# A change to a kernel

A Trainium2 kernel in raw Bass. Each change is traced through the code before it is run; then its result is given, and at the end why.

## The inputs

From the reference program:

~~~python
kernel_name = 'mk_gnn_ffn_d1_gnn_r8_a689a7'
~~~

The reference program's inputs, by name, type and shape:

~~~text
x: float32 [6250, 256]
src: int32 [100000]
dst: int32 [100000]
edge_attr_64: float32 [100000, 64]
edge_weight: float32 [100000]
L0_gnn_Wq: float32 [256, 256]
L0_gnn_bq: float32 [256]
L0_gnn_Wk: float32 [256, 256]
L0_gnn_bk: float32 [256]
L0_gnn_Wv: float32 [256, 256]
L0_gnn_bv: float32 [256]
L0_gnn_We: float32 [64, 32]
L0_gnn_be: float32 [32]
L0_gnn_Wo: float32 [256, 256]
L0_gnn_bo: float32 [256]
L0_gnn_ln1_g: float32 [256]
L0_gnn_ln1_b: float32 [256]
L0_gnn_ln2_g: float32 [256]
L0_gnn_ln2_b: float32 [256]
L0_gnn_W1: float32 [256, 1024]
L0_gnn_b1: float32 [1024]
L0_gnn_W2: float32 [1024, 256]
L0_gnn_b2: float32 [256]
L0_gnn_alpha: float32 [1]
L0_gnn_beta: float32 [1]
L0_ffn_Wg: float32 [256, 8]
L0_ffn_bg: float32 [8]
L0_ffn_W1: float32 [8, 256, 512]
L0_ffn_b1: float32 [8, 512]
L0_ffn_W2: float32 [8, 512, 256]
L0_ffn_b2: float32 [8, 256]
~~~

## The kernel

This version passes the check below. Parts that the changes do not touch are left out, as marked.

~~~python
import concourse.bass as bass
from concourse import mybir
from contextlib import ExitStack
fp32 = mybir.dt.float32
bf16 = mybir.dt.bfloat16
i32 = mybir.dt.int32
u32 = mybir.dt.uint32
ALU = mybir.AluOpType
ACT = mybir.ActivationFunctionType
AX = mybir.AxisListType
P = 128
NODES, D, HEADS, DH = 6250, 256, 8, 32
EDGES, ED = 100000, 64
FF, EXPERTS, EH = 1024, 8, 512
EPS = 1e-5
STATS_UNROLL = 10
KC = D // P
WINDOWS = 50
# ... lines 19 to 31 left out
OUT_WINDOWS = TOKEN_WINDOWS + 2
TILES = (2 * TOKEN_WINDOWS * P + EXPERTS * (2 * P - 1)) // (2 * P) * 2
PAIRS = (2 * TOKEN_WINDOWS * P + EXPERTS * (2 * P - 1)) // (2 * P)
# ... lines 35 to 38 left out
class Tools:
    def __init__(self, nc, ctx):
        self.nc, self.ctx = nc, ctx
    def sb(self, name, shape, dt=fp32):
        return self.ctx.enter_context(self.nc.sbuf_tensor(name, shape, dt))
    def ps(self, name, shape, dt=fp32):
        return self.ctx.enter_context(self.nc.psum_tensor(name, shape, dt))
    def sem(self, name):
        return self.ctx.enter_context(self.nc.semaphore(name))
def setup_phase(nc, g, a):
    with ExitStack() as ctx:
# ... lines 50 to 80 left out
        tp = [t.ps(f"tp_s{u}", [P, 512]) for u in range(2)]
        loaded, consts, chain = t.sem("su_loaded"), t.sem("su_consts"), t.sem("su_chain")
        gathered, rows_out, rows_in = t.sem("su_gathered"), t.sem("su_rows_out"), t.sem("su_rows_in")
        tiles_known, laid, turned, evac = t.sem("su_tiles"), t.sem("su_laid"), t.sem("su_turned"), t.sem("su_evac")
        keys_out, x_in, stats = t.sem("su_keys_out"), t.sem("su_x_in"), t.sem("su_stats")
        block = ctx.enter_context(nc.Block())
# ... lines 87 to 132 left out
        def _(dve):
            count = [0]
            def link(ins):
                count[0] += 1
                ins.then_inc(chain, 1)
                dve.wait_ge(chain, count[0])
# ... lines 139 to 203 left out
        def _(pe):
            pe.wait_ge(counted, 1)
            nc.tensor.matmul(count_ps[:, 0:TABLE_WINDOWS], ones_p[:], each, start=True, stop=True).then_inc(counts_in, 1)
            pe.wait_ge(laid, 1)
            for c in range(SCOLS):
                if c >= 2:
                    pe.wait_ge(evac, c - 1)
                for n, rows in enumerate((key_g, srcf_g, ew_g)):
                    nc.tensor.transpose(tp[c % 2][:, n * P:(n + 1) * P], rows[:, c, :], g.ident[:]).then_inc(turned, 1)
def variances(nc, link, st, tmp, var_ready):
    me, ve, mo, vo = st[:, :, 1], st[:, :, 2], st[:, :, 4], st[:, :, 5]
    s, d, v = tmp[:, 0, :], tmp[:, 1, :], tmp[:, 2, :]
    link(nc.vector.tensor_tensor(s, me, mo, ALU.add))
    link(nc.vector.tensor_tensor(d, me, mo, ALU.subtract))
    link(nc.vector.tensor_tensor(v, ve, vo, ALU.add))
    link(nc.vector.tensor_scalar(v, v, 1.0 / D, EPS, ALU.mult, ALU.add))
    link(nc.vector.tensor_tensor(d, d, d, ALU.mult))
    nc.vector.scalar_tensor_tensor(v, d, 0.25, v, ALU.mult, ALU.add).then_inc(var_ready, 1)
def scales(nc, link, tmp, mv, mv_ready):
    link(nc.vector.reciprocal(mv[:, 0, :], tmp[:, 2, :]))
    nc.vector.scalar_tensor_tensor(mv[:, 1, :], tmp[:, 0, :], -0.5, mv[:, 0, :],
                                   ALU.mult, ALU.mult).then_inc(mv_ready, 1)
def node_phase(nc, g, a):
    HALF = WINDOWS // 2
    with ExitStack() as ctx:
        t = Tools(nc, ctx)
        xs, st = g.xs, g.st
        tmp = t.sb("tmp", [P, 4, WINDOWS])
# ... lines 232 to 234 left out
        xn = t.sb("xn", [P, 2, D])
        xT = t.sb("xT", [P, 2, KC, P])
        kv = g.spare[:, 0:4 * D].rearrange("p (u c) -> p u c", u=2)
        tp = [t.ps(f"tp_a{u}", [P, 512]) for u in range(2)]
        qk_ps = [t.ps(f"qk_ps{u}", [P, 512]) for u in range(2)]
        v_ps = [t.ps(f"v_ps{u}", [P, 512]) for u in range(2)]
        w_in, chain = t.sem("na_w_in"), t.sem("na_chain")
        var_ready, root_ready, mv_ready = t.sem("na_var"), t.sem("na_root"), t.sem("na_mv")
        xn_ready = t.sem("na_xn")
        xn_turned, xT_ready, qkv_taken = t.sem("na_turned"), t.sem("na_xT"), t.sem("na_taken")
        qkv_ready, zeroed = t.sem("na_qkv"), t.sem("na_zeroed")
        kv_out = [t.sem("na_kv_out0"), t.sem("na_kv_out1")]
        block = ctx.enter_context(nc.Block())
# ... lines 248 to 265 left out
        def _(pool):
            nc.gpsimd.memset(g.q[:, WINDOWS:, :], 0.0).then_inc(zeroed, 1)
            pool.wait_ge(zeroed, 1)
        @block.vector
        def _(dve):
            count = [0]
            def link(ins):
                count[0] += 1
                ins.then_inc(chain, 1)
                dve.wait_ge(chain, count[0])
# ... lines 276 to 306 left out
            def trip(i, last_trip):
                for u in range(2):
                    w = i * 2 + u
                    if not (last_trip and u):
                        gain(w + 1, u + 1)
                    dve.wait_ge(qkv_ready, w + 3)
                    nc.vector.tensor_tensor(g.q[:, bass.ds(w, 1), :].rearrange("p o d -> p (o d)"), qk_ps[u][:, 0:D],
                                            bqkv[:, 0:D], ALU.add)
                    dve.wait_ge(kv_out[u], i * 16 + 16)
                    nc.vector.tensor_tensor(kv[:, u, 0:D], qk_ps[u][:, D:2 * D], bqkv[:, D:2 * D], ALU.add)
                    nc.vector.tensor_tensor(kv[:, u, D:2 * D], v_ps[u][:, 0:D], bqkv[:, 2 * D:3 * D],
                                            ALU.add).then_inc(qkv_taken, 1)
# ... lines 319 to 325 left out
        def _(act):
# ... lines 327 to 331 left out
            def norm(w, u):
                act.wait_ge(xn_turned, w + 1)
                nc.scalar.activation(xn[:, u:u + 1, :], xs[:, bass.ds(w, 1), :], ACT.Identity,
                                     bias=g.mv1[:, 1, bass.ds(w, 1)],
                                     scale=g.mv1[:, 0, bass.ds(w, 1)]).then_inc(xn_ready, 1)
            def trip(i, last_trip):
                for u in range(2):
                    w = i * 2 + u
                    if not last_trip:
                        norm(w + 2, u)
# ... lines 342 to 347 left out
        def _(pe):
            def turn(w, u):
                pe.wait_ge(xn_ready, w + 1)
                pe.wait_ge(xT_ready, w + 1)
                for c in range(KC):
                    last = nc.tensor.transpose(tp[u % 2][:, c * P:(c + 1) * P], xn[:, u % 2, c * P:(c + 1) * P], g.ident[:])
                last.then_inc(xn_turned, 1)
            def trip(i, last_trip):
# ... lines 356 to 379 left out
def gather_rows(nc, pool, table, rows, rows_in, staged, stage, carried):
    with pool.Fori(0, TRIPS) as i:
        for p in range(BODY):
            pool.wait_ge(staged, i * BODY + p + 1)
            pool.sem_inc(carried, 1)
# ... lines 385 to 391 left out
    _, values = nc.values_load_multi_w_load_instructions(
        row[0:1, bass.ds(first, count)], engines=[engine], min_val=0, max_val=most,
        skip_runtime_bounds_check_because="each row is worked out on the chip within these bounds, whatever the data is")
    return values
def score_phase(nc, g, a):
    with ExitStack() as ctx:
# ... lines 398 to 421 left out
        staged, w_in = t.sem("sc_staged"), t.sem("sc_w_in")
        block = ctx.enter_context(nc.Block())
# ... lines 424 to 427 left out
        def _(sp):
            def load_edges(n, p):
                sp.wait_ge(ef_free, n + 1)
                sp.dma_start(rel_row[:, p:p + 1, :], rel_units[:, bass.ds(n, 1), :]).then_inc(rel_in[p], 16)
                tiles = values_of(nc, g.tile_row, mybir.EngineType.SP, n * UNIT, UNIT, EDGE_TILES - 1)
                for s, tile in enumerate(tiles):
                    rows = slice(s % 2 * ED, (s % 2 + 1) * ED)
                    sp.dma_start(ef[rows, p, s // 2, :],
                                 ef_t[bass.ds(tile, 1), :, :].rearrange("o d e -> (o d) e")).then_inc(ef_in[p], 16)
            sp.wait_ge(cleared, 2)
            for s in range(2):
                sp.dma_start(we[s * ED:(s + 1) * ED, s * DH:(s + 1) * DH], a.We).then_inc(w_in, 16)
# ... lines 440 to 448 left out
        def _(pool):
# ... lines 450 to 455 left out
            with pool.Fori(0, TRIPS) as i:
                for p in range(BODY):
# ... lines 458 to 461 left out
                    pool.sem_inc(g.carried, 1)
# ... lines 463 to 467 left out
        def _(dve):
            dve.sem_inc(k_free, BODY)
            for p in range(BODY):
                dve.sem_inc(v_out[p], 16)
            dve.sem_inc(ep_used, 2)
            dve.sem_inc(q_used, 2)
# ... lines 474 to 490 left out
            def trip(i, last_trip):
                for p in range(BODY):
                    n = i * BODY + p
                    more = not (last_trip and p == BODY - 1)
                    if more:
                        add_edges(i, n + 1, p + 1)
                    sum_heads(n, p)
                    if more:
                        times_q(n + 1, p + 1)
# ... lines 500 to 511 left out
        def _(act):
            def select(n, slot):
                act.wait_ge(spread, n + 1)
                nc.scalar.activation(far[:, slot % 2, :], spread_ps[slot % 2][:], ACT.Abs,
                                     bias=minus_p[:]).then_inc(far_ready, 1)
                act.wait_ge(far_ready, n + 3)
                act.wait_ge(q_ready, n + 1)
                nc.scalar.activation(onehotT[:, slot % 2, :, :].rearrange("p s m -> p (s m)"), far[:, slot % 2, :],
                                     ACT.Relu, bias=one_p[:], scale=-1.0).then_inc(hot_ready, 1)
            def stage_rows(n, slot):
                act.wait_ge(ep_used, n - BODY + 3)
                nc.scalar.copy(stage[:, slot % BODY, :], g.src[:, bass.ds(n * UNIT, UNIT)]).then_inc(staged, 1)
# ... lines 524 to 527 left out
            def trip(i, last_trip):
                for p in range(BODY):
                    n = i * BODY + p
                    store_values(i, n, p)
                    if not last_trip:
                        stage_rows(n + BODY, p)
                    if not (last_trip and p == BODY - 1):
                        select(n + 1, p + 1)
# ... lines 536 to 548 left out
        def _(pe):
# ... lines 550 to 561 left out
            def trip(i, last_trip):
# ... lines 563 to 577 left out
            pe.sem_inc(ef_free, BODY)
            pe.sem_inc(far_ready, 2)
            pe.sem_inc(q_ready, 2)
# ... lines 581 to 589 left out
            pe.wait_ge(w_in, 32)
# ... lines 591 to 596 left out
def softmax_phase(nc, g, a):
    with ExitStack() as ctx:
# ... lines 599 to 610 left out
        gap_ready, chain = t.sem("mx_gap"), t.sem("mx_chain")
        weighted, turned, taken = t.sem("mx_weighted"), t.sem("mx_turned"), t.sem("mx_taken")
# ... lines 613 to 615 left out
        block = ctx.enter_context(nc.Block())
# ... lines 617 to 622 left out
        def _(dve):
            count = [0]
            def link(ins):
                count[0] += 1
                ins.then_inc(chain, 1)
                dve.wait_ge(chain, count[0])
# ... lines 629 to 634 left out
            for b in range(BATCHES):
                dve.wait_ge(turned, b + 1)
                nc.vector.tensor_copy(sT_flat[:, b * 512:(b + 1) * 512], tps[b % 2][:]).then_inc(taken, 1)
            dve.wait_ge(taken, BATCHES)
            def sweep(turn, gaps, data, out, last, step):
# ... lines 640 to 643 left out
                dve.wait_ge(row_ready, turn + 1)
                ps = row_ps[0:1, 0:2 * P].rearrange("o (n c h) -> o n h c", n=2, h=HEADS)
# ... lines 646 to 658 left out
                dve.wait_ge(carry_ready, turn + 1)
# ... lines 660 to 676 left out
        def _(act):
            act.wait_ge(ends_ready, 1)
            act.dma_start(gap[0:P - HEADS, CHUNK:CHUNK + 1], gap[HEADS:P, 0:1]).then_inc(gap_ready, 16)
            for b in range(BATCHES):
                if b == 0:
                    act.wait_ge(max_ready, 1)
                nc.scalar.activation(sT_flat[:, b * 512:(b + 1) * 512], sT_flat[:, b * 512:(b + 1) * 512],
                                     ACT.Exp).then_inc(exp_ready, 1)
        @block.tensor
        def _(pe):
            pe.wait_ge(weighted, CHUNKS)
            for b in range(BATCHES):
# ... lines 689 to 692 left out
                last.then_inc(turned, 1)
            for turn in range(2):
                pe.wait_ge(ends_ready, turn + 1)
# ... lines 696 to 698 left out
                pe.wait_ge(shift_ready, turn + 1)
# ... lines 700 to 707 left out
def gather_phase(nc, g, a):
    RING = 4
    LAPS = GROUPS // RING
    with ExitStack() as ctx:
# ... lines 712 to 723 left out
        block = ctx.enter_context(nc.Block())
# ... lines 725 to 728 left out
        def _(sp):
            with sp.Fori(0, LAPS) as i:
                for r in range(RING):
                    j = i * RING + r
                    base = base_of(mybir.EngineType.SP, j)
                    sp.wait_ge(summed, j + 1)
                    sp.dma_start(v[:, r, :, 0:D], v_steps[:, bass.ds(base, UNIT), :]).then_inc(v_in[r], 16)
        @block.scalar
        def _(act):
            act.wait_ge(cleared, 2)
            with act.Fori(0, LAPS) as i:
                for r in range(RING):
                    j = i * RING + r
                    act.wait_ge(placed, j + 1)
                    for s in range(UNIT):
                        nc.scalar.activation(far[:, r % 2, s, :], g.iota_row[:], ACT.Abs, bias=place[:, r, s:s + 1],
                                             scale=-1.0).then_inc(far_ready, 1)
                    act.wait_ge(summed, j + 1)
                    act.wait_ge(far_ready, (j + 1 + RING) * UNIT)
                    nc.scalar.activation(onehot[:, r, :, :], far[:, r % 2, :, :], ACT.Relu,
                                         bias=one_p[:], scale=-1.0).then_inc(selected, 1)
        @block.gpsimd
        def _(pool):
            nc.gpsimd.memset(one_p[:], 1.0).then_inc(cleared, 1)
            pool.sem_inc(far_ready, RING * UNIT)
            with pool.Fori(0, LAPS) as i:
                for r in range(RING):
                    j = i * RING + r
                    base = base_of(mybir.EngineType.Pool, j)
                    pool.wait_ge(far_ready, (j + 1) * UNIT)
                    nc.gpsimd.tensor_tensor(place[:, r, :], g.rel[:, bass.ds(base, UNIT)],
                                            bcast(g.first_key[:, bass.ds(j, 1)], [P, UNIT]), ALU.subtract).then_inc(placed, 1)
                    pool.wait_ge(summed, j + 1)
                    nc.gpsimd.tensor_copy(v[:, r, :, D:ACC], g.scores[:, bass.ds(base, UNIT), :]).then_inc(exp_in, 1)
        @block.vector
        def _(dve):
# ... lines 765 to 782 left out
            nc.vector.memset(g.acc[:], 0.0).then_inc(cleared, 1)
            dve.sem_inc(added, RING)
# ... lines 785 to 791 left out
        def _(pe):
            pe.sem_inc(summed, RING)
            with pe.Fori(0, LAPS) as i:
                for r in range(RING):
                    j = i * RING + r
                    pe.wait_ge(selected, j + 1)
                    pe.wait_ge(weighted, j + 1)
                    pe.wait_ge(added, j + 1)
                    for s in range(UNIT):
                        last = nc.tensor.matmul(sum_ps[r][:, 0:ACC], onehot[:, r, s, :], v[:, r, s, :],
                                                start=(s == 0), stop=(s == UNIT - 1))
                    last.then_inc(summed, 1)
def attention_out_phase(nc, g, a):
    PAIRS_W = WINDOWS // 2
    with ExitStack() as ctx:
# ... lines 807 to 813 left out
        st, tmp = t.sb("st_o", [P, WINDOWS, 6]), t.sb("tmp_o", [P, 3, WINDOWS])
        tp = [t.ps(f"tp_o{u}", [P, 512]) for u in range(2)]
        ps = [t.ps(f"ps_o{u}", [P, 512]) for u in range(2)]
        w_in, x_in = t.sem("ao_w_in"), [t.sem("ao_x_in0"), t.sem("ao_x_in1")]
        chain, attn_ready, turned, attnT_ready = t.sem("ao_chain"), t.sem("ao_attn"), t.sem("ao_turned"), t.sem("ao_attnT")
        bo_ready, with_bo = t.sem("ao_bo"), t.sem("ao_with_bo")
        h0_ready, proj_ready, x1_ready, stats = t.sem("ao_h0"), t.sem("ao_proj"), t.sem("ao_x1"), t.sem("ao_stats")
        ffn_in = t.sem("ao_ffn_in")
        var_ready, root_ready, mv_ready = t.sem("ao_var"), t.sem("ao_root"), t.sem("ao_mv")
        block = ctx.enter_context(nc.Block())
        x_w = a.x.rearrange("(w p) d -> p w d", p=P)
        def pairs(eng, step, tail):
            trips = (PAIRS_W - tail) // 2
            with eng.Fori(0, trips) as i:
# ... lines 828 to 832 left out
        def _(sp):
            def load(n, u, i, more):
                sp.wait_ge(h0_ready, n + 1)
                sp.dma_start(xs[:, u, :, :], x_w[:, bass.ds(n * 2, 2), :]).then_inc(x_in[u], 16)
            sp.dma_start(wo[:], a.Wo.rearrange("(c p) n -> p c n", p=P)).then_inc(w_in, 16)
            sp.dma_start(bo[:, 0, :], bcast(a.bo, [P, D])).then_inc(w_in, 16)
            sp.dma_start(alpha[:], bcast(a.alpha, [P, 1])).then_inc(w_in, 16)
            sp.sem_inc(h0_ready, 2)
            w1, w2, b1, b2, beta, gain, bias = g.ffn_weights
            sp.dma_start(w1[:], a.W1.rearrange("(c p) n -> p c n", p=P)).then_inc(ffn_in, 16)
            sp.dma_start(w2[:], a.W2.rearrange("(c p) n -> p c n", p=P)).then_inc(ffn_in, 16)
            with nc.allow_non_contiguous_dma(reason="short vectors"):
                for into, vector in ((b1, a.b1), (gain, a.ln2_g), (bias, a.ln2_b)):
# ... lines 846 to 853 stand in the diff
                pool.wait_ge(h0_ready, n + 3)
                nc.gpsimd.tensor_tensor(h0[:, u, :, :], h0[:, u, :, :], bcast(bo[:], [P, 2, D]), ALU.add).then_inc(with_bo, 1)
            pool.wait_ge(bo_ready, 1)
            pairs(pool, add_bias, 0)
        @block.vector
        def _(dve):
            count = [0]
            def link(ins):
                count[0] += 1
                ins.then_inc(chain, 1)
                dve.wait_ge(chain, count[0])
            def divide(n, u):
                heads = [P, 2, HEADS, DH]
                o = g.acc[:, bass.ds(n * 2, 2), 0:D].rearrange("p s (h d) -> p s h d", d=DH)
                nc.vector.tensor_tensor(attn[:, u, :, :].rearrange("p s (h d) -> p s h d", d=DH), o,
                                        bcast(rs[:, bass.ds(n * 2, 2), :][:, :, :, None], heads),
                                        ALU.mult).then_inc(attn_ready, 1)
            def finish(n, u, i, more):
                if more:
                    dve.wait_ge(turned, n + 1)
# ... lines 874 to 879 left out
                for s in range(2):
                    nc.vector.bn_stats(st[:, bass.ds(n * 2 + s, 1), :], g.acc[:, bass.ds(n * 2 + s, 1), 0:D]).then_inc(stats, 1)
            dve.sem_inc(x1_ready, 2)
            dve.wait_ge(w_in, 48)
# ... lines 884 to 889 left out
            dve.wait_ge(stats, WINDOWS)
            variances(nc, link, st, tmp, var_ready)
            dve.wait_ge(root_ready, 1)
            scales(nc, link, tmp, g.mv1, mv_ready)
            dve.wait_ge(mv_ready, 1)
        @block.scalar
        def _(act):
            def take_turned(n, u):
                act.wait_ge(turned, n + 1)
                nc.scalar.copy(attnT[:, u, :, :].rearrange("p s d -> p (s d)"), tp[u][:]).then_inc(attnT_ready, 1)
            def normed_x(n, u, i, more):
# ... lines 901 to 904 left out
                for s in range(2):
                    w = n * 2 + s
                    last = nc.scalar.activation(h0[:, u, s, :], xs[:, u, s, :], ACT.Identity, bias=g.mv0[:, 1, bass.ds(w, 1)],
                                                scale=g.mv0[:, 0, bass.ds(w, 1)])
# ... lines 909 to 911 left out
            act.wait_ge(var_ready, 1)
            nc.scalar.activation(tmp[:, 2, :], tmp[:, 2, :], ACT.Sqrt).then_inc(root_ready, 1)
        @block.tensor
        def _(pe):
            def turn(n, u):
                pe.wait_ge(attn_ready, n + 1)
                for s in range(2):
                    for c in range(KC):
                        cols = slice(c * P, (c + 1) * P)
                        last = nc.tensor.transpose(tp[u][:, s * D + c * P:s * D + (c + 1) * P], attn[:, u, s, cols], g.ident[:])
                last.then_inc(turned, 1)
            def project(n, u, i, more):
# ... lines 924 to 927 left out
                for s in range(2):
                    for c in range(KC):
                        last = nc.tensor.matmul(ps[u][:, s * D:(s + 1) * D], attnT[:, u, s, c * P:(c + 1) * P], wo[:, c, :],
                                                start=(c == 0), stop=(c == KC - 1))
                last.then_inc(proj_ready, 1)
            pe.wait_ge(w_in, 48)
            turn(0, 0)
            pairs(pe, project, 1)
def ffn_weights(t):
    FC = FF // P
    return (t.sb("w1_f", [P, KC, FF]), t.sb("w2_f", [P, FC, D]), t.sb("b1_f", [P, FC]), t.sb("b2_f", [P, D]),
            t.sb("beta", [P, 1]), t.sb("gain_f", [P, KC]), t.sb("bias_f", [P, KC]))
def ffn_phase(nc, g, a):
    HALF = WINDOWS // 2
    FC = FF // P
    HR = 4
    with ExitStack() as ctx:
# ... lines 945 to 947 left out
        xn = t.sb("xn_f", [P, 2, D])
        xT = t.sb("xT_f", [P, KC, 2 * P])
# ... lines 950 to 978 stand in the diff
                    last = nc.vector.tensor_scalar(xn[:, s:s + 1, :], g.acc[:, bass.ds(w, 1), 0:D],
                                                   g.mv1[:, 0, bass.ds(w, 1)], g.mv1[:, 1, bass.ds(w, 1)], ALU.mult, ALU.add)
                last.then_inc(xn_ready, 1)
            def gain(n):
                dve.wait_ge(turned, n + 1)
                for c in range(KC):
# ... lines 985 to 995 stand in the diff
                dve.wait_ge(part_ready, i * 2 + 4)
                x1 = g.acc[:, bass.ds(i * 2, 2), 0:D]
                nc.vector.scalar_tensor_tensor(x1, part[:], beta[:], x1, ALU.mult, ALU.add).then_inc(x2_ready, 1)
# ... lines 999 to 1029 stand in the diff
                pe.wait_ge(xn_ready, n + 1)
                for c in range(KC):
                    for s in range(2):
# ... lines 1033 to 1039 stand in the diff
                    for c in range(KC):
                        last = nc.tensor.matmul(h_ps[f % HR][:, 0:2 * P], w1[:, c, f * P:(f + 1) * P], xT[:, c, :],
                                                start=(c == 0), stop=(c == KC - 1))
# ... lines 1043 to 1048 stand in the diff
                        if s == 0 and f % HR == 0:
                            pe.wait_ge(h_act, i * FC + f + 2 * HR)
# ... lines 1051 to 1073 stand in the diff
        total, rank = t.sb("total", [P, EXPERTS, SLOTS_W]), t.sb("rank", [P, EXPERTS, SLOTS_W])
        ran = t.sb("ran", [P, EXPERTS, SLOTS_W])
        ones = t.sb("ones_r", [P, EXPERTS * SLOTS_W])
        before = t.sb("before", [P, P])
        iota_p = t.sb("iota_p_r", [P, 1])
        ends, starts, pairs, pair_ends = (t.sb(name, [P, EXPERTS]) for name in ("ends_r", "starts_r", "pairs_r", "pair_ends"))
        pairs_i = t.sb("pairs_i", [P, EXPERTS], i32)
# ... lines 1081 to 1083 left out
        SETS = SLOTS_W // SET
        tile_i = t.sb("tile_i_r", [P, SLOTS_W], i32)
        tile_f, lane_f = t.sb("tile_f_r", [P, SLOTS_W]), t.sb("lane_f_r", [P, SLOTS_W])
# ... lines 1087 to 1108 stand in the diff
            sp.dma_start(g.w2[:].rearrange("p e c n -> p (e c) n"),
                         a.E2.rearrange("e (c p) n -> p (e c) n", p=P)).then_inc(weights_in, 16)
            with nc.allow_non_contiguous_dma(reason="short vectors"):
                sp.dma_start(g.b1[:], a.eb1.rearrange("e (c p) -> p e c", p=P)).then_inc(weights_in, 16)
            sp.dma_start(g.b2[:].rearrange("p e d -> p (e d)"), bcast(a.eb2, [P, EXPERTS * D])).then_inc(weights_in, 16)
# ... lines 1114 to 1128 stand in the diff
        @block.gpsimd
        def _(pool):
            nc.gpsimd.iota(iota_p[:], [[0, 1]], base=0, channel_multiplier=1,
                           allow_small_or_imprecise_dtypes=True).then_inc(consts, 1)
            nc.gpsimd.memset(ones[:], 1.0).then_inc(consts, 1)
            nc.gpsimd.iota(token[:].rearrange("p (w k) -> p w k", k=2), [[P, W], [0, 2]], base=1, channel_multiplier=1,
                           allow_small_or_imprecise_dtypes=True).then_inc(consts, 1)
# ... lines 1136 to 1158 stand in the diff
            def link(ins):
# ... lines 1160 to 1183 stand in the diff
            by_expert = [P, W, EXPERTS]
            experts = bcast(g.iota_row[:, None, 0:EXPERTS], by_expert)
            link(nc.vector.tensor_tensor(scores, scores, bcast(bg[:, None, :], by_expert), ALU.add))
            for k in range(2):
                link(nc.vector.tensor_reduce(out=best[:], in_=scores, op=ALU.max, axis=AX.X))
                link(nc.vector.tensor_tensor(work[:], scores, bcast(best[:, :, None], by_expert), ALU.is_equal))
                link(nc.vector.scalar_tensor_tensor(work[:], work[:], -float(EXPERTS), experts, ALU.mult, ALU.add))
                link(nc.vector.tensor_reduce(out=chosen[:], in_=work[:], op=ALU.min, axis=AX.X))
                link(nc.vector.scalar_tensor_tensor(work[:], experts, -float(EXPERTS), bcast(chosen[:, :, None], by_expert),
# ... lines 1193 to 1235 left out
            for e in range(EXPERTS):
                link(nc.vector.scalar_tensor_tensor(of_pair[:], g.iota_row[0:1, 0:PAIRS], pair_ends[0:1, e:e + 1],
                                                    of_pair[:], ALU.is_ge, ALU.add))
            link(nc.vector.tensor_scalar(of_pair[:], of_pair[:], float(EXPERTS - 1), None, ALU.min))
            link(nc.vector.tensor_copy(g.expert_row[:], of_pair[:]))
            dve.wait_ge(tokens_sum, SETS)
            sums = token_ps[:, 0:TILES]
            link(nc.vector.scalar_tensor_tensor(spare_row[:], sums, 0.0, spare_row[:], ALU.is_equal, ALU.mult))
            link(nc.vector.scalar_tensor_tensor(spare_row[:], sums, -1.0, spare_row[:], ALU.add, ALU.add))
# ... lines 1245 to 1274 stand in the diff
                for n, weights in enumerate((ones[:, 0:P], before[:])):
                    nc.tensor.matmul(count_ps[2 * h + n][:, 0:HALF_E * SLOTS_W], weights, slots,
                                     start=True, stop=True).then_inc(counted, 1)
            for n in range(SETS):
                pe.wait_ge(hot_tile, n + 1)
                for k in range(SET):
                    pe.wait_ge(hot_lane, n * SET + k + 1)
                    last = nc.tensor.matmul(token_ps[:, 0:TILES], in_lane[:, n % 2, k, :], in_tile[:, n % 2, k, :],
                                            start=(n + k == 0), stop=(n == SETS - 1 and k == SET - 1))
                last.then_inc(tokens_sum, 1)
def expert_phase(nc, g, a):
    HC = EH // P
    RING = 4
    LAST = PAIRS - 1
    with ExitStack() as ctx:
        t = Tools(nc, ctx)
        x = t.sb("x_m", [P, RING, 2, D])
        xT = t.sb("xT_m", [P, 2, KC, 2 * P])
# ... lines 1293 to 1295 left out
        tp = [t.ps(f"tp_m{u}", [P, 512]) for u in range(2)]
        h_ps = [t.ps(f"h_ps_m{f}", [P, 512]) for f in range(HC)]
        y_ps = [t.ps(f"y_ps_m{u}", [P, 512]) for u in range(2)]
        x_in = [t.sem(f"mo_x_in{r}") for r in range(RING)]
        turned, fed, h_ready, h_act = t.sem("mo_turned"), t.sem("mo_fed"), t.sem("mo_h"), t.sem("mo_hact")
        y_ready, res_ready, added, left = t.sem("mo_y"), t.sem("mo_res"), t.sem("mo_added"), t.sem("mo_left")
        block = ctx.enter_context(nc.Block())
# ... lines 1303 to 1305 left out
        def _(pool):
            def gather(n):
                r = n % RING
                if n >= RING:
                    pool.wait_ge(turned, n - RING + 1)
                pool.sem_inc(g.carried, 1)
# ... lines 1312 to 1316 left out
            def add(n):
                if n >= 1:
                    pool.wait_ge(added, n * 32)
                    pool.sem_inc(left, 1)
                pool.wait_ge(res_ready, n + 3)
                pool.sem_inc(g.carried, 1)
# ... lines 1323 to 1327 left out
            pool.sem_inc(left, 2)
# ... lines 1329 to 1336 left out
        def _(dve):
            def feed(n, u, expert):
                dve.wait_ge(turned, n + 1)
                dve.wait_ge(h_ready, n * HC + 1)
                nc.vector.tensor_copy(xT[:, u, :, :].rearrange("p c n -> p (c n)"), tp[u][:])
                nc.vector.tensor_copy(w1[:, u:u + 1, :], g.w1[:, bass.ds(expert, 1), :]).then_inc(fed, 1)
            def take(n, u, expert):
                dve.wait_ge(y_ready, n + 3)
                dve.wait_ge(left, n + 1)
                nc.vector.tensor_tensor(res[:, u, :, :], y_ps[u][:].rearrange("p (s d) -> p s d", s=2),
                                        bcast(g.b2[:, bass.ds(expert, 1), :], [P, 2, D]), ALU.add).then_inc(res_ready, 1)
            dve.sem_inc(fed, 2)
            dve.sem_inc(res_ready, 2)
# ... lines 1350 to 1361 left out
        def _(act):
            def hidden(n, u):
                expert = expert_of(mybir.EngineType.Activation, n)
                act.wait_ge(y_ready, n + 1)
                for f in range(HC):
                    act.wait_ge(h_ready, (n + 2) * HC + f + 1)
                    nc.scalar.activation(hT[:, u, f, :], h_ps[f][:, 0:2 * P], ACT.Gelu,
                                         bias=g.b1[:, bass.ds(expert, 1), f]).then_inc(h_act, 1)
            act.sem_inc(h_act, HC)
            with act.Fori(0, PAIRS // 2) as i:
                for u in range(2):
                    hidden(i * 2 + u, u)
            for n in range(PAIRS // 2 * 2, PAIRS):
                hidden(n, n % 2)
        @block.tensor
        def _(pe):
            def turn(n, r, trip):
                pe.wait_ge(x_in[r], trip * 32 + 32)
                pe.wait_ge(fed, n + 1)
                for c in range(KC):
                    for s in range(2):
                        last = nc.tensor.transpose(tp[r % 2][:, (2 * c + s) * P:(2 * c + s + 1) * P],
                                                   x[:, r, s, c * P:(c + 1) * P], g.ident[:])
                last.then_inc(turned, 1)
            def up(n, u):
                pe.wait_ge(fed, n + 3)
                for f in range(HC):
                    pe.wait_ge(h_act, n * HC + f + 1)
# ... lines 1390 to 1393 left out
            def down(n, u):
                expert = expert_of(mybir.EngineType.PE, n)
                pe.wait_ge(h_act, n * HC + 2 * HC)
# ... lines 1397 to 1403 left out
            pe.sem_inc(y_ready, 2)
            pe.sem_inc(h_ready, 2 * HC)
# ... lines 1406 to 1420 left out
def program(nc, a):
    with ExitStack() as ctx:
# ... lines 1423 to 1425 left out
        g.ident = t.sb("ident", [P, P])
        g.iota_row = t.sb("iota_row", [P, P])
        g.ones = t.sb("ones", [1, P])
        g.mv0, g.mv1, g.mv2 = (t.sb(f"mv{n}", [P, 2, WINDOWS]) for n in range(3))
        g.r1 = t.sb("r1", [P, TABLE_WINDOWS * ACC])
        g.acc = g.r1[:, :].rearrange("p (w c) -> p w c", c=ACC)
        with ExitStack() as edge_ctx:
# ... lines 1433 to 1444 left out
            x_or_keys = t.sb("x_or_keys", [P, max(WINDOWS * D, KEYS + BODY * UNIT * 2 * D)])
            g.xs = x_or_keys[:, 0:WINDOWS * D].rearrange("p (w d) -> p w d", d=D)
            g.spare = x_or_keys[:, WINDOWS * D:]
            g.kv_rows = x_or_keys[:, KEYS:KEYS + BODY * UNIT * 2 * D].rearrange("p (n s c) -> p n s c", n=BODY, s=UNIT)
            g.gap = x_or_keys[:, 0:CHUNK + 1]
            g.st = t.sb("x_stats", [P, WINDOWS, 6])
            setup_phase(nc, g, a)
            g.q = g.r1[:, 0:TABLE_WINDOWS * D].rearrange("p (w d) -> p w d", d=D)
            node_phase(nc, g, a)
            score_phase(nc, g, a)
# ... lines 1455 to 1460 stand in the diff
            ffn_phase(nc, g, a)
        g.token_of = t.sb("token_of", [P, TILES], i32)
        g.expert_row = t.sb("expert_row", [1, PAIRS], i32)
        g.w1 = t.sb("expert_w1", [P, EXPERTS, KC * EH])
        g.w2 = t.sb("expert_w2", [P, EXPERTS, EH // P, D])
        g.b1, g.b2 = t.sb("expert_b1", [P, EXPERTS, EH // P]), t.sb("expert_b2", [P, EXPERTS, D])
# ... lines 1467 to 1470 left out
def kernel(**inputs):
# ... lines 1472 to 1507 left out
    a.xn_d = nc.dram_tensor("xn_table", (OUT_WINDOWS * P, D), fp32, kind="Internal").ap()
# ... lines 1509 to 1513 left out
~~~

## The check

Each version is built for the chip and then run in the instruction-level simulator with its race detector on. The run must end, and the outputs must be finite and agree with the reference within bounds. A version can fail by a data race, a semaphore race, a deadlock, NaN or inf, wrong values, a read of memory that it has not written, or a refusal by the build. The simulator fills memory that was never written with NaN and refuses most reads of bytes that still belong to an earlier tile.

## Change 1, to the kernel above

~~~diff
--- before.py
+++ after.py
@@ -846,8 +846,9 @@
                     sp.dma_start(into[:], vector.rearrange("o (c p) -> p (o c)", p=P)).then_inc(ffn_in, 16)
             sp.dma_start(b2[:], bcast(a.b2, [P, D])).then_inc(ffn_in, 16)
             sp.dma_start(beta[:], bcast(a.beta, [P, 1])).then_inc(ffn_in, 16)
+            sp.dma_start(g.wg[:], a.Wg.rearrange("(c p) n -> p c n", p=P)).then_inc(ffn_in, 16)
             pairs(sp, load, 0)
-            sp.wait_ge(ffn_in, 112)
+            sp.wait_ge(ffn_in, 128)
         @block.gpsimd
         def _(pool):
             def add_bias(n, u, i, more):
@@ -950,29 +951,42 @@
         hT = t.sb("hT", [P, FC, 2 * P])
         part = t.sb("part", [P, 2, D])
         st, tmp = t.sb("st_f", [P, WINDOWS, 6]), t.sb("tmp_f", [P, 3, WINDOWS])
+        xg = t.sb("xg", [P, 2, D])
+        xgT = t.sb("xgT", [P, KC, 2 * P])
         tp = t.ps("tp_f", [P, 512])
+        tpg = t.ps("tp_g", [P, 512])
         h_ps = [t.ps(f"h_ps{u}", [P, 512]) for u in range(HR)]
         y_ps = [t.ps(f"y_ps{u}", [P, 512]) for u in range(2)]
         x_in = t.sem("ff_x_in")
-        chain, xn_ready, turned, xT_ready = t.sem("ff_chain"), t.sem("ff_xn"), t.sem("ff_turned"), t.sem("ff_xT")
+        xn_ready, turned, xT_ready = t.sem("ff_xn"), t.sem("ff_turned"), t.sem("ff_xT")
         h_ready, h_act, y_ready = t.sem("ff_h"), t.sem("ff_h_act"), t.sem("ff_y")
         part_ready, x2_ready, y_done, stats = t.sem("ff_part"), t.sem("ff_x2"), t.sem("ff_ydone"), t.sem("ff_stats")
         var_ready, root_ready, mv_ready = t.sem("ff_var"), t.sem("ff_root"), t.sem("ff_mv")
+        parts, recip = t.sem("ff_parts"), t.sem("ff_recip")
+        xg_ready, xg_turned, xgT_ready, xg_out = t.sem("ff_xg"), t.sem("ff_xg_turned"), t.sem("ff_xgT"), t.sem("ff_xg_out")
+        gate_ready, gs_ready = t.sem("ff_gate"), t.sem("ff_gs")
+        gate_ps = y_ps[0][:, D:D + 2 * EXPERTS]
         block = ctx.enter_context(nc.Block())
         x_w = a.x.rearrange("(w p) d -> p w d", p=P)
+        xn_w = a.xn_d.rearrange("(w p) d -> p w d", p=P)
+        LAST = HALF - 1
         @block.sync
         def _(sp):
-            sp.sem_inc(y_done, 1)
-            with sp.Fori(0, HALF) as i:
+            def load(i):
                 sp.wait_ge(y_done, i + 1)
                 sp.dma_start(xs[:], x_w[:, bass.ds(i * 2, 2), :]).then_inc(x_in, 16)
+            def store(i):
+                sp.wait_ge(xg_ready, i + 1)
+                sp.dma_start(xn_w[:, bass.ds(i * 2, 2), :], xg[:]).then_inc(xg_out, 16)
+            sp.sem_inc(y_done, 1)
+            load(0)
+            with sp.Fori(1, HALF) as i:
+                load(i)
+                store(i - 1)
+            store(LAST)
+            sp.wait_ge(xg_out, HALF * 16)
         @block.vector
         def _(dve):
-            count = [0]
-            def link(ins):
-                count[0] += 1
-                ins.then_inc(chain, 1)
-                dve.wait_ge(chain, count[0])
             def norm(n):
                 for s in range(2):
                     w = n * 2 + s
@@ -985,11 +999,42 @@
                     last = nc.vector.tensor_scalar(xT[:, c, :], tp[:, c * 2 * P:(c + 1) * 2 * P],
                                                    g2[:, c:c + 1], bb2[:, c:c + 1], ALU.mult, ALU.add)
                 last.then_inc(xT_ready, 1)
-            def trip(i, last_trip):
+            def variance(i):
+                two = st[:, bass.ds(i * 2, 2), :]
+                me, ve, mo, vo = two[:, :, 1], two[:, :, 2], two[:, :, 4], two[:, :, 5]
+                s, d, v = (tmp[:, n, bass.ds(i * 2, 2)] for n in range(3))
+                dve.wait_ge(stats, i * 2 + 2)
+                nc.vector.tensor_tensor(s, me, mo, ALU.add).then_inc(parts, 1)
+                nc.vector.tensor_tensor(d, me, mo, ALU.subtract).then_inc(parts, 1)
+                nc.vector.tensor_tensor(v, ve, vo, ALU.add).then_inc(parts, 1)
+                dve.wait_ge(parts, i * 5 + 3)
+                nc.vector.tensor_scalar(v, v, 1.0 / D, EPS, ALU.mult, ALU.add).then_inc(parts, 1)
+                nc.vector.tensor_tensor(d, d, d, ALU.mult).then_inc(parts, 1)
+                dve.wait_ge(parts, i * 5 + 5)
+                nc.vector.scalar_tensor_tensor(v, d, 0.25, v, ALU.mult, ALU.add).then_inc(var_ready, 1)
+            def scale(i):
+                dve.wait_ge(root_ready, i + 1)
+                nc.vector.reciprocal(g.mv2[:, 0, bass.ds(i * 2, 2)], tmp[:, 2, bass.ds(i * 2, 2)]).then_inc(recip, 1)
+                dve.wait_ge(recip, i + 1)
+                nc.vector.scalar_tensor_tensor(g.mv2[:, 1, bass.ds(i * 2, 2)], tmp[:, 0, bass.ds(i * 2, 2)], -0.5,
+                                               g.mv2[:, 0, bass.ds(i * 2, 2)], ALU.mult, ALU.mult).then_inc(mv_ready, 1)
+            def take_xgT(i):
+                dve.wait_ge(xg_turned, i + 1)
+                dve.wait_ge(gate_ready, i + 1)
+                nc.vector.tensor_copy(xgT[:].rearrange("p c n -> p (c n)"), tpg[:]).then_inc(xgT_ready, 1)
+            def take_gates(i):
+                dve.wait_ge(gate_ready, i + 2)
+                nc.vector.tensor_copy(g.gs[:, bass.ds(i * 2, 2), :],
+                                      gate_ps.rearrange("p (s e) -> p s e", s=2)).then_inc(gs_ready, 1)
+            def trip(i, first_trips, last_trip):
                 if not last_trip:
                     dve.wait_ge(turned, i + 1)
                     norm(i + 1)
                     gain(i + 1)
+                if first_trips != 0:
+                    scale(i - 1)
+                if first_trips is None:
+                    take_gates(i - 2)
                 for s in range(2):
                     dve.wait_ge(y_ready, i * 2 + s + 3)
                     nc.vector.tensor_tensor(part[:, s, :], y_ps[s][:, 0:D], b2[:], ALU.add).then_inc(part_ready, 1)
@@ -999,31 +1044,54 @@
                 dve.wait_ge(x2_ready, i + 1)
                 dve.wait_ge(x_in, i * 16 + 16)
                 nc.vector.tensor_tensor(x1, x1, xs[:], ALU.add).then_inc(y_done, 1)
+                if first_trips != 0:
+                    take_xgT(i - 1)
                 dve.wait_ge(y_done, i + 2)
                 for s in range(2):
                     nc.vector.bn_stats(st[:, bass.ds(i * 2 + s, 1), :], g.acc[:, bass.ds(i * 2 + s, 1), 0:D]).then_inc(stats, 1)
+                variance(i)
             dve.sem_inc(part_ready, 2)
+            dve.sem_inc(gate_ready, 1)
             norm(0)
             gain(0)
-            with dve.Fori(0, HALF - 1) as i:
-                trip(i, False)
-            trip(HALF - 1, True)
-            dve.wait_ge(stats, WINDOWS)
-            variances(nc, link, st, tmp, var_ready)
-            dve.wait_ge(root_ready, 1)
-            scales(nc, link, tmp, g.mv2, mv_ready)
-            dve.wait_ge(mv_ready, 1)
+            trip(0, 0, False)
+            trip(1, 1, False)
+            with dve.Fori(2, LAST) as i:
+                trip(i, None, False)
+            trip(LAST, None, True)
+            scale(LAST)
+            take_gates(LAST - 1)
+            take_xgT(LAST)
+            take_gates(LAST)
+            dve.wait_ge(gs_ready, HALF)
         @block.scalar
         def _(act):
-            act.sem_inc(h_act, HR)
-            with act.Fori(0, HALF) as i:
+            def hidden(i):
                 act.wait_ge(y_ready, i * 2 + 2)
                 for f in range(FC):
                     act.wait_ge(h_ready, i * FC + f + 1)
                     nc.scalar.activation(hT[:, f, :], h_ps[f % HR][:, 0:2 * P], ACT.Gelu,
                                          bias=b1[:, f:f + 1]).then_inc(h_act, 1)
-            act.wait_ge(var_ready, 1)
-            nc.scalar.activation(tmp[:, 2, :], tmp[:, 2, :], ACT.Sqrt).then_inc(root_ready, 1)
+            def final_norm(i):
+                act.wait_ge(var_ready, i + 1)
+                v = tmp[:, 2, bass.ds(i * 2, 2)]
+                nc.scalar.activation(v, v, ACT.Sqrt).then_inc(root_ready, 1)
+                act.wait_ge(mv_ready, i + 1)
+                act.wait_ge(xg_turned, i)
+                act.wait_ge(xg_out, i * 16)
+                for s in range(2):
+                    w = i * 2 + s
+                    last = nc.scalar.activation(xg[:, s:s + 1, :], g.acc[:, bass.ds(w, 1), 0:D], ACT.Identity,
+                                                bias=g.mv2[:, 1, bass.ds(w, 1)], scale=g.mv2[:, 0, bass.ds(w, 1)])
+                last.then_inc(xg_ready, 1)
+            act.sem_inc(h_act, HR)
+            hidden(0)
+            hidden(1)
+            final_norm(0)
+            with act.Fori(2, HALF) as i:
+                hidden(i)
+                final_norm(i - 1)
+            final_norm(LAST)
         @block.tensor
         def _(pe):
             def turn(n):
@@ -1033,7 +1101,23 @@
                         last = nc.tensor.transpose(tp[:, (2 * c + s) * P:(2 * c + s + 1) * P],
                                                    xn[:, s, c * P:(c + 1) * P], g.ident[:])
                 last.then_inc(turned, 1)
-            def trip(i, last_trip):
+            def turn_final(i):
+                pe.wait_ge(xg_ready, i + 1)
+                pe.wait_ge(xgT_ready, i + 1)
+                for c in range(KC):
+                    for s in range(2):
+                        last = nc.tensor.transpose(tpg[:, (2 * c + s) * P:(2 * c + s + 1) * P],
+                                                   xg[:, s, c * P:(c + 1) * P], g.ident[:])
+                last.then_inc(xg_turned, 1)
+            def gates(i):
+                pe.wait_ge(xgT_ready, i + 2)
+                pe.wait_ge(gs_ready, i)
+                for s in range(2):
+                    for c in range(KC):
+                        last = nc.tensor.matmul(gate_ps[:, s * EXPERTS:(s + 1) * EXPERTS], xgT[:, c, s * P:(s + 1) * P],
+                                                g.wg[:, c, :], start=(c == 0), stop=(c == KC - 1))
+                last.then_inc(gate_ready, 1)
+            def trip(i, first_trips, last_trip):
                 pe.wait_ge(xT_ready, i + 1)
                 for f in range(FC):
                     pe.wait_ge(h_act, i * FC + f + 1)
@@ -1043,6 +1127,8 @@
                     last.then_inc(h_ready, 1)
                 if not last_trip:
                     turn(i + 1)
+                if first_trips is None:
+                    gates(i - 2)
                 pe.wait_ge(part_ready, i * 2 + 2)
                 for s in range(2):
                     for f in range(FC):
@@ -1051,23 +1137,27 @@
                         last = nc.tensor.matmul(y_ps[s][:, 0:D], hT[:, f, s * P:(s + 1) * P], w2[:, f, :],
                                                 start=(f == 0), stop=(f == FC - 1))
                     last.then_inc(y_ready, 1)
+                if first_trips != 0:
+                    turn_final(i - 1)
             pe.sem_inc(y_ready, 2)
+            pe.sem_inc(xgT_ready, 1)
             turn(0)
-            with pe.Fori(0, HALF - 1) as i:
-                trip(i, False)
-            trip(HALF - 1, True)
+            trip(0, 0, False)
+            trip(1, 1, False)
+            with pe.Fori(2, LAST) as i:
+                trip(i, None, False)
+            trip(LAST, None, True)
+            gates(LAST - 1)
+            turn_final(LAST)
+            gates(LAST)
 def route_phase(nc, g, a):
     W = TOKEN_WINDOWS
     SLOTS_W = 2 * W
     HALF_E = EXPERTS // 2
     with ExitStack() as ctx:
         t = Tools(nc, ctx)
-        wg, bg = t.sb("wg", [P, KC, EXPERTS]), t.sb("bg", [P, EXPERTS])
-        XR = 4
-        xn = t.sb("xn_r", [P, XR, 2, D])
+        gs, bg = g.gs, t.sb("bg", [P, EXPERTS])
         zeros = t.sb("zeros_r", [P, D])
-        xT = t.sb("xT_r", [P, 2, KC, 2 * P])
-        gs = t.sb("gs", [P, WINDOWS, EXPERTS])
         best, chosen = t.sb("best", [P, W]), t.sb("chosen", [P, W])
         work = t.sb("work", [P, W, EXPERTS])
         hot = t.sb("hot", [P, EXPERTS, W, 2])
@@ -1087,22 +1177,16 @@
         token = t.sb("token_r", [P, SLOTS_W])
         spare_row = t.sb("spare_row", [P, TILES])
         in_tile, in_lane = t.sb("in_tile", [P, 2, SET, TILES]), t.sb("in_lane", [P, 2, SET, P])
-        tp = [t.ps(f"tp_r{u}", [P, 512]) for u in range(2)]
-        gate_ps = [t.ps(f"gate_ps{u}", [P, 512]) for u in range(2)]
         count_ps = [t.ps(f"count_ps{n}", [P, 512]) for n in range(4)]
-        token_ps = gate_ps[0]
+        token_ps = t.ps("token_ps", [P, 512])
         w_in, weights_in, y_out = t.sem("rt_w_in"), t.sem("rt_weights_in"), t.sem("rt_y_out")
-        xn_ready, turned, xT_ready = t.sem("rt_xn"), t.sem("rt_turned"), t.sem("rt_xT")
-        gate_ready, gs_ready = t.sem("rt_gate"), t.sem("rt_gs")
         consts, chain, hot_ready, counted = t.sem("rt_consts"), t.sem("rt_chain"), t.sem("rt_hot"), t.sem("rt_counted")
         hot_tile, hot_lane, tokens_sum = t.sem("rt_hot_tile"), t.sem("rt_hot_lane"), t.sem("rt_tokens_sum")
-        xn_out = [t.sem(f"rt_xn_out{r}") for r in range(XR)]
         zeros_out = t.sem("rt_zeros_out")
         block = ctx.enter_context(nc.Block())
         xn_w = a.xn_d.rearrange("(w p) d -> p w d", p=P)
         @block.sync
         def _(sp):
-            sp.dma_start(wg[:], a.Wg.rearrange("(c p) n -> p c n", p=P)).then_inc(w_in, 16)
             sp.dma_start(bg[:], bcast(a.bg, [P, EXPERTS])).then_inc(w_in, 16)
             sp.dma_start(g.w1[:].rearrange("p e (c n) -> p (e c) n", c=KC),
                          a.E1.rearrange("e (c p) n -> p (e c) n", p=P)).then_inc(weights_in, 16)
@@ -1114,15 +1198,6 @@
             sp.dma_start(a.out.rearrange("(w p) d -> p w d", p=P), g.acc[:, 0:OUT_WINDOWS, 0:D]).then_inc(y_out, 16)
             sp.wait_ge(consts, 4)
             sp.dma_start(xn_w[:, WINDOWS, :], zeros[:]).then_inc(zeros_out, 16)
-            def store(n, r):
-                sp.wait_ge(xn_ready, n + 1)
-                sp.dma_start(xn_w[:, bass.ds(n * 2, 2), :], xn[:, r, :, :]).then_inc(xn_out[r], 16)
-            with sp.Fori(0, WINDOWS // 8) as i:
-                for r in range(XR):
-                    store(i * XR + r, r)
-            store(WINDOWS // 2 - 1, 0)
-            for r in range(XR):
-                sp.wait_ge(xn_out[r], 16 * (len(range(r, WINDOWS // 2, XR)) + 1))
             sp.wait_ge(zeros_out, 16)
             sp.wait_ge(weights_in, 64)
             sp.wait_ge(y_out, 16)
@@ -1136,23 +1211,6 @@
             nc.gpsimd.memset(zeros[:], 0.0).then_inc(consts, 1)
             nc.gpsimd.iota(spare_row[:].rearrange("p (n s) -> p n s", s=2), [[0, TILES // 2], [P, 2]], base=W * P + 1,
                            channel_multiplier=1, allow_small_or_imprecise_dtypes=True).then_inc(consts, 1)
-        @block.scalar
-        def _(act):
-            def norm_pair(n, r, trip):
-                act.wait_ge(turned, n + 1)
-                act.wait_ge(xn_out[r], trip * 16 + 16)
-                for s in range(2):
-                    w = n * 2 + s
-                    last = nc.scalar.activation(xn[:, r, s:s + 1, :], g.acc[:, bass.ds(w, 1), 0:D], ACT.Identity,
-                                                bias=g.mv2[:, 1, bass.ds(w, 1)], scale=g.mv2[:, 0, bass.ds(w, 1)])
-                last.then_inc(xn_ready, 1)
-            act.sem_inc(turned, 2)
-            for r in range(XR):
-                act.sem_inc(xn_out[r], 16)
-            with act.Fori(0, WINDOWS // 8) as i:
-                for r in range(XR):
-                    norm_pair(i * XR + r, r, i)
-            norm_pair(WINDOWS // 2 - 1, 0, WINDOWS // 8)
         @block.vector
         def _(dve):
             count = [0]
@@ -1160,24 +1218,7 @@
                 count[0] += 1
                 ins.then_inc(chain, 1)
                 dve.wait_ge(chain, count[0])
-            def take_xT(n, u):
-                dve.wait_ge(turned, n + 3)
-                dve.wait_ge(gate_ready, n + 1)
-                nc.vector.tensor_copy(xT[:, u, :, :].rearrange("p c n -> p (c n)"), tp[u][:]).then_inc(xT_ready, 1)
-            def take_gates(n, u):
-                dve.wait_ge(gate_ready, n + 3)
-                nc.vector.tensor_copy(gs[:, bass.ds(n * 2, 2), :],
-                                      gate_ps[u][:, 0:2 * EXPERTS].rearrange("p (s e) -> p s e", s=2)).then_inc(gs_ready, 1)
-            dve.sem_inc(xT_ready, 2)
-            dve.sem_inc(gs_ready, 2)
-            take_xT(0, 0)
-            with dve.Fori(0, WINDOWS // 4) as i:
-                for u in range(2):
-                    take_xT(i * 2 + u + 1, 1 - u)
-                    take_gates(i * 2 + u, u)
-            take_gates(WINDOWS // 2 - 1, 0)
-            dve.wait_ge(gs_ready, WINDOWS // 2 + 2)
-            dve.wait_ge(w_in, 32)
+            dve.wait_ge(w_in, 16)
             dve.wait_ge(consts, 5)
             link(nc.vector.tensor_scalar(before[:], g.iota_row[:], iota_p[:], None, ALU.is_gt))
             scores = gs[:, 0:W, :]
@@ -1245,30 +1286,6 @@
             link(nc.vector.tensor_copy(g.token_of[:], spare_row[:]))
         @block.tensor
         def _(pe):
-            def turn(n, r):
-                pe.wait_ge(xn_ready, n + 1)
-                pe.wait_ge(xT_ready, n + 1)
-                for c in range(KC):
-                    for s in range(2):
-                        last = nc.tensor.transpose(tp[r % 2][:, (2 * c + s) * P:(2 * c + s + 1) * P],
-                                                   xn[:, r, s, c * P:(c + 1) * P], g.ident[:])
-                last.then_inc(turned, 1)
-            def gates(n, u):
-                pe.wait_ge(xT_ready, n + 3)
-                pe.wait_ge(gs_ready, n + 1)
-                for s in range(2):
-                    for c in range(KC):
-                        last = nc.tensor.matmul(gate_ps[u][:, s * EXPERTS:(s + 1) * EXPERTS], xT[:, u, c, s * P:(s + 1) * P],
-                                                wg[:, c, :], start=(c == 0), stop=(c == KC - 1))
-                last.then_inc(gate_ready, 1)
-            pe.sem_inc(gate_ready, 2)
-            pe.wait_ge(w_in, 32)
-            turn(0, 0)
-            with pe.Fori(0, WINDOWS // 8) as i:
-                for r in range(XR):
-                    turn(i * XR + r + 1, (r + 1) % XR)
-                    gates(i * XR + r, r % 2)
-            gates(WINDOWS // 2 - 1, 0)
             pe.wait_ge(hot_ready, 1)
             for h in range(2):
                 slots = hot[:, h * HALF_E:(h + 1) * HALF_E, :, :].rearrange("p e w k -> p (e w k)")
@@ -1455,6 +1472,7 @@
             softmax_phase(nc, g, a)
             gather_phase(nc, g, a)
         t = Tools(nc, ctx)
+        g.gs, g.wg = t.sb("gs", [P, WINDOWS, EXPERTS]), t.sb("wg", [P, KC, EXPERTS])
         with ExitStack() as ffn_ctx:
             g.ffn_weights = ffn_weights(Tools(nc, ffn_ctx))
             attention_out_phase(nc, g, a)
~~~

### Trace

**Step 1. Hunks in order.**
- attention_out, SP: one more DMA into `g.wg`; `ffn_in` wait 112 to 128.
- ffn names: `xg`, `xgT`, bank `tpg`; `gate_ps = y_ps[0][:, D:D + 2 * EXPERTS]`; new semaphores; `chain` dropped.
- ffn SP: `load`/`store`, xn_d rows written here.
- ffn DVE: `variance`, `scale`, `take_xgT`, `take_gates` per trip.
- ffn ACT: `hidden`, `final_norm`.
- ffn PE: `turn_final`, `gates`.
- route: the norm, transpose and gate pipeline removed; `token_ps` gets its own bank; `w_in` 32 to 16.
- program: `g.gs`, `g.wg` allocated before `ffn_ctx`.

**Step 2. Weights and space.** The DMAs on `ffn_in` are w1, w2, three vectors, b2, beta and now wg: 8 × 16 = 128. SP waits 128 before the block ends, so PE in the next block reads a filled `g.wg`. Per partition, `gs` takes 50·8·4 = 1600 bytes, `wg` 64, `xg` and `xgT` 2048 each; route loses 8192 + 4096. Growth is small. PSUM in ffn is tp, tpg, 4 h_ps and 2 y_ps, which is 8 banks, the full count. Route drops to 5.

**Step 3. Does each row of statistics arrive in order?** Trip i: `bn_stats` gives `stats` 2i+2, and `variance` waits `i * 2 + 2`. `parts` rises 5 per trip; waits 5i+3 and 5i+5 fit for i = 0 (3, 5) and i = 24 (123, 125). `var_ready` i+1 releases the Sqrt, whose `root_ready` i+1 releases `scale(i)`; `recip` i+1 stands between the reciprocal and its reader. `mv_ready` i+1 releases the two ACT norms. Columns of `tmp` and `mv2` differ by trip, so trip i+1 overwrites nothing still read. The same-engine read-after-write pairs all have a wait.

**Step 4. Can `xg` be overwritten early?** `final_norm(i)` waits `xg_turned` i and `xg_out` 16i. At i = 0 both are 0. At i = 5, transposes 0..4 and stores 0..4 have completed. Store i is issued only after `xg_ready` i+1, itself behind `xg_out` 16i, so one store is in flight and no partial increments mix. SP drains `xg_out` at 400. Rows 0..49 of xn_d are written; route still writes row block `WINDOWS` from `zeros`.

**Step 5. Do the loops hang?** Trip 0: no scale or gates. Trip 1: DVE `scale(0)` needs ACT's `final_norm(0)`, after `hidden(1)`, which needs PE's up matmuls of trip 1; those need xT from `gain(1)`, done in trip 0. PE's down matmuls then need `part_ready` 4, i.e. 2 + 2 from trip 0. PE `turn_final(0)` needs `xg_ready` 1 and `xgT_ready` 1 (the seed). DVE `take_xgT(0)` needs `xg_turned` 1 and `gate_ready` 1 (seed). Trip 2: `gates(0)` needs `xgT_ready` 2, met, and `gs_ready` 0. `take_gates(0)` needs `gate_ready` 2, met by `gates(0)`. Trip 24: `gates(22)` needs `xgT_ready` 24 = 1 + 23; `take_gates(22)` needs `gate_ready` 24 = 1 + 23. Tail: `gates(23)` needs 25 = 1 + 24; `turn_final(24)` needs `xg_ready` 25; `take_xgT(24)` needs `gate_ready` 25; `gates(24)` needs `xgT_ready` 26 and `gs_ready` 24. No cycle appears.

**Step 6. Does the shared bank lose an accumulation?** `gate_ps` occupies columns 256..271 of the bank holding `y_ps[0][:, 0:D]`. On PE `gates(i-2)` runs whole before the down matmuls of trip i, each with its own `start` and `stop`. The Trainium skill's PSUM page says the first matmul's flag clears bits over the bank but not data, so finished gate values survive. No group is left open across another's start.

**Step 7. Is `gates(i-2)` writing the bank while DVE reads `y_ps[0]` of trip i-1?** It waits `xgT_ready` i, which needs `take_xgT(i-2)`, issued in DVE trip i-1 after `part_ready` and `x2_ready` waits that follow both `part` adds. That direction is ordered.

**Step 8. Is the opposite direction ordered: DVE reading `gate_ps` against PE's down matmuls into the same bank?** PE in trip i issues `gates(i - 2)`, then `pe.wait_ge(part_ready, i * 2 + 2)`, then writes `y_ps[s][:, 0:D]` for s = 0. For i = 2, `part_ready` 6 is 2 seeded plus 4 from trips 0 and 1: already met. The other wait is `h_act` i·8+f+8: for f = 0 it is 24 = 4 + 16 + 4, four activations of trip 2; for f = 4 it is 28, all eight. Neither comes after `take_gates(0)`. On PE the wait `gs_ready` stands only in `gates`, for the next gate write.

DVE in trip 2 runs `scale(1)` before `take_gates(0)`. `scale(1)` needs `root_ready` 2, from `final_norm(1)`, which ACT issues after the whole of `hidden(2)`. So the read begins once all eight activations are done, exactly when PE's f = 4..7 matmuls for s = 0, fp32 with 256 columns each, are released. The copy of 16 columns on all 128 partitions can fall inside that stream, on the same bank and all four quadrants, with only disjoint columns between them. The PSUM page says a TensorE write and a VectorE read on one bank and quadrant at once raise a collision, disjoint columns included. The pair recurs in every trip 2 to 24.

**Step 9. Other bank pairs.** `tpg` is read under `xg_turned` i+1 and rewritten only under `xgT_ready` i+1: ordered. `take_gates(23)` meets no down matmul, and `gates(24)` waits `gs_ready` 24. `y_ps[0]` read in trip i follows `y_ready` 2i+3, while PE is in `y_ps[1]`: separate banks.

**Step 10. Route and operands.** `gs` comes complete through `dve.wait_ge(gs_ready, HALF)` at the end of ffn. `w_in` has one DMA left, `bg`, hence 16. `consts` 5 still counts five Pool instructions. `token_ps` is opened by a `start` matmul. New DVE and ACT operands are fp32, with one PSUM input at most; matmul outputs are 8 columns in one bank.

**Step 11. Weighing.** Waits, counts, space and data order close. One fault stands: `take_gates(i - 2)` reads the bank of `y_ps[0]` with nothing ordering it against the down matmuls of trip i, and the timing puts them together. The bytes are disjoint, so values would be right where bank conflicts are not checked; that is the main way to a pass. The forecast is a PSUM bank conflict, first met in trip 2.

Verdict before the run: it fails with a data race (chance of passing: 35 in 100).

### Result

The version failed with a data race.

~~~text
PsumBankConflict: PSUM bank conflict (core 0): DVE READ(y_ps0) and the earlier PE WRITE(y_ps0) both use PSUM bank 6, partitions 0-31, and nothing orders them: the earlier instruction is PE instruction #3244 and engine DVE is only synchronized with PE instructions through #3236.
Prior Instruction I-3773 :  PE Matmult out=[dt.float32@y_ps0_set:[[512, 128], [1, 256]]] in=[dt.float32@w2_f_set+1792:[[2048, 128], [1, 256]], dt.float32@hT_set+1792:[[2048, 128], [1, 128]]] start_tensor_calc=False stop_tensor_calc=True tile_size=(128, 128) tile_position=(0, 0)  update:S[ff_y]++1
Current Instruction I-3266 : DVE TensorCopy out=[dt.float32@gs_set:R[DVE_tmp_3275][[400, 128], [1, 16]]] in=[dt.float32@y_ps0_set+256:[[512, 128], [1, 16]]]  update:S[ff_gs]++1
~~~

## Trying a fix

Step 8 found it: in bank 6 (`y_ps0`), DVE's read of columns 256..271 with `S[ff_gs]++1` is `take_gates(i - 2)`, and PE's write with `S[ff_y]++1` ends the s = 0 down matmuls. PE needs a wait on `gs_ready` before them.

~~~diff
--- before.py
+++ after.py
@@ -1130,4 +1130,5 @@
                 if first_trips is None:
                     gates(i - 2)
+                    pe.wait_ge(gs_ready, i - 1)
                 pe.wait_ge(part_ready, i * 2 + 2)
                 for s in range(2):
~~~

`gs_ready` reaches i - 1 when `take_gates(i - 2)` completes, so the down matmuls of trip i follow the read. The risk is a cycle: that read needs `scale(i - 1)`, hence the Sqrt after `hidden(i)`, which needs only the up matmuls of trip i and downs of trip i - 1, all earlier on PE. `take_gates(i - 1)` needs later gates, so the count admits no early increment. A separate hidden fault remains possible. Chance of passing: 88 in 100.

The patched version passed the check.

The pass confirms that `pe.wait_ge(gs_ready, i - 1)` orders trip i's down matmuls after `take_gates(i - 2)`, with no deadlock; the patched version was not run on a chip. It cures the fault. It gives up starting those matmuls after four activations: the copy stands behind `scale(i - 1)`, hence behind all of `hidden(i)` and the Sqrt. Moving `take_gates(i - 2)` before `scale(i - 1)`, with the new wait kept, would avoid that. So would a bank of its own for `gate_ps`, but one would have to be freed first, since this phase already uses all eight. The move of `take_gates(i - 2)` was not run here.

## Why change 1 failed

The deciding rule is the message's, and the Trainium skill's PSUM page has it too: two engines need ordering per bank and quadrant, even on disjoint columns. Before the change, `y_ps[0]` held only the down product, guarded by `part_ready`, and the gates were written in route, to two banks apart from the down product, guarded by `gs_ready`.

On a chip the page gives an error and wrong reads where accesses coincide; whether they would here was not run.

The trace in hindsight. Step 8 decided it. The result settles that pair and agrees with the bank count of step 2: two transpose banks and four `h_ps` put `y_ps0` at bank 6, as reported.

One overstatement in step 8: the read begins "exactly when PE's f = 4..7 matmuls for s = 0" are released. It begins later: `scale(1)` waits for the Sqrt, then `recip`, before the copy. So step 11's "the timing puts them together" is unproved; missing order alone decides. The counts 28 = 4 + 24 in step 8, 400 = 25 × 16 in step 4 and 26 = 1 + 25 in step 5 hold. Step 8 rests on no left-out line. The patched version passed with one wait added, so no second fault was hidden from the check.

To carry over. When a small matmul result is tucked into the free columns of a PSUM bank used by another accumulation, check that every read of it is ordered against all TensorE writes to that bank and quadrant, not only against writes to its own columns.
